# A change to a kernel

A Trainium2 kernel in raw Bass. Each change is traced through the code before it is run; then its result is given, and at the end why.

## The inputs

From the reference program:

~~~python
kernel_name = 'mk_vit_tower_postln_d1_tok_img256_r4_0518bb'
~~~

The reference program's inputs, by name, type and shape:

~~~text
x: float32 [16, 1, 1024, 64]
L0_tok_d_gamma_batched: float32 [1024, 1024]
L0_tok_Wq: float32 [64, 64]
L0_tok_bq: float32 [64]
L0_tok_Wk: float32 [64, 64]
L0_tok_bk: float32 [64]
L0_tok_Wv: float32 [64, 64]
L0_tok_bv: float32 [64]
L0_tok_Wo: float32 [64, 64]
L0_tok_bo: float32 [64]
L0_tok_prelu_a: float32 []
L0_attn_conv_w: float32 [64, 64, 5]
L0_attn_conv_b: float32 [64]
L0_attn_sqrt_beta: float32 [1, 1, 64]
L0_attn_ln_w: float32 [64]
L0_attn_ln_b: float32 [64]
L0_attn_q_w: float32 [64, 64]
L0_attn_q_b: float32 [64]
L0_attn_k_w: float32 [64, 64]
L0_attn_k_b: float32 [64]
L0_attn_v_w: float32 [64, 64]
L0_attn_v_b: float32 [64]
L0_attn_out_w: float32 [64, 64]
L0_attn_out_b: float32 [64]
L0_attn_gammas: float32 [8, 1, 1]
L0_ffn_router_w: float32 [32, 64]
L0_ffn_router_b: float32 [32]
L0_ffn_W1: float32 [32, 64, 16]
L0_ffn_b1: float32 [32, 16]
L0_ffn_W2: float32 [32, 16, 64]
L0_ffn_b2: float32 [32, 64]
~~~

## The kernel

This version passes the check below. Parts that the changes do not touch are left out, as marked.

~~~python
import math
from contextlib import ExitStack
import concourse.bass as bass
from concourse import mybir
ALU = mybir.AluOpType
ACT = mybir.ActivationFunctionType
AX = mybir.AxisListType
F32 = mybir.dt.float32
BF16 = mybir.dt.bfloat16
DS = bass.ds
P = 128
B, T, D = 16, 1024, 64
NB = T // P
H, DK = 8, 8
TAPS = 5
E, HID = 32, 16
KP = 96
NPART = 3
VW = DK + 1
G = 2
HP = H // G
NSTEP = B * HP
ORDER = (7, 0, 6, 1, 5, 2, 4, 3)
UNITS = [(g, qb) for g in range(G) for qb in ORDER]
NU = len(UNITS)
HEADW = sum(P * (qb + 1) for qb in range(NB))
OFF = [P * qb * (qb + 1) // 2 for qb in range(NB)]
LAG = 2
GROUPS = [(u, j, min(4, qb + 1 - j)) for u, (g, qb) in enumerate(UNITS) for j in range(0, qb + 1, 4)]
NG = len(GROUPS)
NQ = NU // 4
MASKED = -1e32
LN_FLOOR = math.log(1e-5)
def alone(eng, sem):
    eng.sem_inc(sem("passed"), 1)
def setup_phase(nc, a, st, hold):
    ident, identb, maskb, pos, gam = hold["ident"], hold["identb"], hold["maskb"], hold["pos"], hold["gam"]
    with ExitStack() as c:
        sb = lambda n, s, d=F32: c.enter_context(nc.sbuf_tensor(n, s, d))
        sem = lambda n: c.enter_context(nc.semaphore(n))
        maskf = sb("maskf", [P, P])
        e = sb("gam_exp", [P, 4, H])
        par = sb("par", [P, H, 2])
        loaded, ab, ex, ln, sp, stored, rc = (sem("set_" + n) for n in
                                              ("loaded", "abs", "exp", "ln", "sp", "stored", "rc"))
        conv = sem("set_conv")
        with nc.Block() as block:
            @block.sync
            def _(sp_):
                sp_.dma_start(ident[:], a["c_ident"]).then_inc(loaded, 16)
                sp_.dma_start(maskf[:], a["c_mask"]).then_inc(loaded, 16)
                sp_.dma_start(pos[:], a["c_pos"]).then_inc(loaded, 16)
                sp_.dma_start(gam[:], a["gammas"]).then_inc(loaded, 16)
                sp_.wait_ge(sp, 4)
                with sp_.Fori(0, B) as b:
                    for s in range(HP):
                        sp_.dma_start(st["par"][DS(b * HP + s, 1)].rearrange("a p g k -> (a p) g k"),
                                      par[:, s * G:(s + 1) * G, :]).then_inc(stored, 16)
                sp_.wait_ge(stored, 16 * NSTEP)
            @block.vector
            def _(dve):
# ... lines 62 to 68 left out
                dve.tensor_scalar(par[:, :, 0], e[:, 3], -1.0, None, ALU.mult).then_inc(sp, 1)
                dve.reciprocal(e[:, 0], e[:, 3]).then_inc(sp, 1)
                dve.wait_ge(sp, 3)
                dve.scalar_tensor_tensor(par[:, :, 1], e[:, 0], LN_FLOOR ** 2, e[:, 0], ALU.mult, ALU.mult).then_inc(sp, 1)
            @block.scalar
            def _(act):
                act.wait_ge(ab, 1)
                act.activation(e[:, 1], e[:, 0], ACT.Exp, scale=-1.0).then_inc(ex, 1)
                act.wait_ge(ex, 1)
                act.activation(e[:, 2], e[:, 1], ACT.Ln, bias=1.0).then_inc(ln, 1)
def token_phase(nc, a, st, hold):
    ident = hold["ident"]
    with ExitStack() as c:
        sb = lambda n, s, d=F32: c.enter_context(nc.sbuf_tensor(n, s, d))
        names = {}
        def sem(n):
            if n not in names:
                names[n] = c.enter_context(nc.semaphore("a_" + n))
            return names[n]
# ... lines 88 to 111 left out
        qk = sb("qk", [P, T])
# ... lines 113 to 115 left out
        p0, p1, p2, p3 = (c.enter_context(nc.psum_tensor(f"pa{i}", [P, T], F32)) for i in range(4))
# ... lines 117 to 141 left out
                            sp.dma_start(st["qk"][DS(b * D, D), w, r], part[w * D:(w + 1) * D, r, :]).then_inc(sem("qk_stored"), 16)
# ... lines 143 to 146 left out
            def _(pool):
                with pool.Fori(0, B) as b:
                    pool.wait_ge(sem("h1"), b + 1)
                    alone(pool, sem)
                    pool.tensor_copy(h1[:, :, 1, :], h1[:, :, 0, :]).then_inc(sem("h1_twice"), 1)
                    pool.wait_ge(sem("part0"), b + 1 + 1)
                    pool.tensor_tensor(rest[:], qk[:], part[:, 0, :], ALU.subtract).then_inc(sem("rest"), 1)
# ... lines 154 to 179 left out
                        dve.wait_ge(sem("scores"), NB * b + s + 1)
# ... lines 181 to 262 left out
                            last.then_inc(sem("scores"), 1)
# ... lines 264 to 302 left out
def attention_phase(nc, a, st, hold):
    ident, identb, maskb, pos = hold["ident"], hold["identb"], hold["maskb"], hold["pos"]
    with ExitStack() as c:
        sb = lambda n, s, d=F32: c.enter_context(nc.sbuf_tensor(n, s, d))
        names = {}
        def sem(n):
            if n not in names:
                names[n] = c.enter_context(nc.semaphore("b_" + n))
            return names[n]
        qs = [[sb(f"qs{p}{g}", [KP, T], BF16) for g in range(G)] for p in range(2)]
        ks = [[sb(f"ks{p}{g}", [KP, T], BF16) for g in range(G)] for p in range(2)]
        xe = [sb(f"xe{p}", [P, G, HEADW]) for p in range(2)]
        vals = [sb(f"vals{p}", [P, NB, G * VW]) for p in range(2)]
        par = [sb(f"par{p}", [P, G, 2]) for p in range(2)]
        NSC = 3
        behind = sb("behind", [P, NSC, T // 2 + 1])
        negmax = sb("negmax", [P, 2, NU])
        rtot = sb("rtot", [P, 2, NU])
        max2 = sb("max2", [P, 2, NU])
        pt = [sb(f"pt{i}", [P, 512]) for i in range(2)]
        ot = [sb(f"ot{i}", [P, 512]) for i in range(2)]
        o = sb("o", [P, G, NB, VW])
        s1 = [c.enter_context(nc.psum_tensor(f"s1_{i}", [P, T], F32)) for i in range(2)]
        s2 = c.enter_context(nc.psum_tensor("s2", [P, T], F32))
        tp = c.enter_context(nc.psum_tensor("tp", [P, 512], F32))
        op = c.enter_context(nc.psum_tensor("op", [P, 512], F32))
        POOL_ODD = lambda u: u % 2 == 0
        NODD = sum(not POOL_ODD(u) for u in range(NU))
        width = lambda u: P * (UNITS[u][1] + 1)
        def span(p, u, k0=0, k1=None):
            g, qb = UNITS[u]
            return xe[p][:, g, OFF[qb] + k0:OFF[qb] + (width(u) if k1 is None else k1)]
        def plane(p, u, odd):
            g, qb = UNITS[u]
            return xe[p][:, g, OFF[qb] + odd:OFF[qb] + width(u):2]
        def tail(u, shift):
            h = width(u) // 2
            return behind[:, u % NSC, T // 2 - h + shift:T // 2 + shift]
        def scores(pe, dst, p, u):
            g, qb = UNITS[u]
            w = width(u)
            q = qs[p][g][:, qb * P:(qb + 1) * P]
            for lo in range(0, w, 512):
                hi = min(lo + 512, w)
                pe.matmul(dst[:, lo:hi], q, ks[p][g][:, lo:hi], start=True, stop=hi < w)
            return pe.matmul(dst[:, w - P:w], identb[:], maskb[:], start=False, stop=True)
        def pe_front(pe, m, p, u, turn):
            g, qb = UNITS[u]
            if u % NB == 0:
                pe.wait_ge(sem(f"qk_loaded{g}{p}"), 32 * NPART * turn + 32 * NPART)
            if u >= 2 or not isinstance(m, int) or m > 0:
                pe.wait_ge(sem("exp1"), NU * m + u - 1)
            scores(pe, s1[u % 2], p, u).then_inc(sem("scores1"), 1)
        def pe_back_scores(pe, m, p, u):
            pe.wait_ge(sem("weighted"), NU * m + u + 1)
            scores(pe, s2, p, u).then_inc(sem("scores2"), 1)
        def pe_values(pe, m, p, k, turn):
            u, j0, n = GROUPS[k]
            g, qb = UNITS[u]
            pe.wait_ge(sem("exp2"), NG * m + k + 1)
            if k == 0:
                pe.wait_ge(sem(f"v_loaded{p}"), 32 * turn + 32)
            if j0 == 0 and u % 4 == 0:
                pe.wait_ge(sem("ot"), NQ * m + u // 4 + 1)
            for i in range(n):
                j = j0 + i
                last = pe.matmul(op[32 * i:32 * i + VW, (u % 4) * P:(u % 4 + 1) * P],
                                 vals[p][:, j, g * VW:(g + 1) * VW], pt[k % 2][:, i * P:(i + 1) * P],
                                 start=j0 == 0, stop=j + 4 > qb)
            last.then_inc(sem("products"), 1)
        def pe_back_products(pe, m, p, u, turn):
            for k, (gu, j0, n) in enumerate(GROUPS):
                if gu != u:
                    continue
                if j0 == 0:
                    pe.wait_ge(sem("shifted"), NU * m + u + 1)
                if k >= 1:
                    pe.wait_ge(sem("exp2"), NG * m + k)
                if j0 == 0 and (u == 0 or u % 4 == 2 and u > 4):
                    pe.wait_ge(sem("o"), NU * m + 4 * (u // 4) + 1)
                for i in range(n):
                    last = pe.transpose(tp[:, i * P:(i + 1) * P], span(p, u, (j0 + i) * P, (j0 + i + 1) * P), ident[:])
                last.then_inc(sem("transposed"), 1)
                if k >= 1:
                    pe_values(pe, m, p, k - 1, turn)
        def pe_out(pe, m, q):
            k = [i for i, (u, _, _) in enumerate(GROUPS) if u // 4 == q][-1]
            pe.wait_ge(sem("ot"), NQ * m + q + 1 + 1)
            done = [i for i, (u, _, _) in enumerate(GROUPS) if u <= min(4 * q + 5, NU - 1)][-1]
            pe.wait_ge(sem("exp2"), NG * m + done + 1)
            for i in range(4):
                last = pe.transpose(tp[:, i * P:(i + 1) * P], ot[q % 2][:, i * P:(i + 1) * P], ident[:])
            last.then_inc(sem("rows"), 1)
        def pe_step(pe, front, back, p, turn, bturn):
            for s in range(NU + LAG + 1):
                if back is not None and s - LAG >= 0 and s - LAG < NU:
                    u = s - LAG
                    pe_back_scores(pe, back, 1 - p, u)
                if front is not None and s < NU:
                    pe_front(pe, front, p, s, turn)
                u = s - LAG - 1
                if back is not None and 0 <= u < NU:
                    pe_back_products(pe, back, 1 - p, u, bturn)
                    if u % 4 == 1 and u > 4:
                        pe_out(pe, back, u // 4 - 1)
            if back is not None:
                pe_values(pe, back, 1 - p, NG - 1, bturn)
                pe_out(pe, back, NQ - 1)
        def act_step(act, front, back, p, turn, bturn):
            bp = 1 - p
            if back is not None:
                for g in range(G):
                    act.wait_ge(sem("clipped"), NU * back + NB * (g + 1))
                    act.activation(xe[bp][:, g, :], xe[bp][:, g, :], ACT.Sqrt).then_inc(sem("dist"), 1)
                for g in range(G):
                    act.wait_ge(sem("dist"), G * back + g + 1)
                    if g == 0:
                        act.wait_ge(sem(f"v_loaded{bp}"), 32 * bturn + 32)
                    act.activation(xe[bp][:, g, :], xe[bp][:, g, :], ACT.Exp, scale=par[bp][:, g, 0:1]).then_inc(sem("effect"), 1)
            for s in range(NU + LAG + 1):
                if front is not None and s < NU:
                    act.wait_ge(sem("negmax"), NU * front + s + 1)
                    act.activation(span(p, s), s1[s % 2][:, 0:width(s)], ACT.Exp, bias=negmax[:, p, s:s + 1]).then_inc(sem("exp1"), 1)
                u = s - LAG - 1
                if back is not None and 0 <= u < NU:
                    for k, (gu, j0, n) in enumerate(GROUPS):
                        if gu != u:
                            continue
                        act.wait_ge(sem("transposed"), NG * back + k + 1)
                        if k >= 2:
                            act.wait_ge(sem("products"), NG * back + k - 1)
                        act.activation(pt[k % 2][:, 0:n * P], tp[:, 0:n * P], ACT.Exp, scale=-1.0).then_inc(sem("exp2"), 1)
        def dve_out(dve, m, q):
            dve.wait_ge(sem("rows"), NQ * m + q + 1)
            if q == 0:
                dve.wait_ge(sem("o_stored"), 16 * m + 1)
            for i in range(4):
                g, qb = UNITS[4 * q + i]
                dve.tensor_reduce(o[:, g, qb, :], tp[:, i * P:(i + 1) * P].rearrange("p (j d) -> p d j", d=32)[:, 0:VW, 0:min(4, qb + 1)],
                                  AX.X, ALU.add).then_inc(sem("o"), 1)
        def dve_ot(dve, m, q):
            k = [i for i, (u, _, _) in enumerate(GROUPS) if u // 4 == q][-1]
            dve.wait_ge(sem("products"), NG * m + k + 1)
            dve.tensor_copy(ot[q % 2][:], op[:]).then_inc(sem("ot"), 1)
        def dve_step(dve, front, back, p, turn, bturn):
            bp = 1 - p
            for s in range(NU + LAG + 3):
                if front is not None and s < NU:
                    dve.wait_ge(sem("scores1"), NU * front + s + 1)
                    dve.tensor_reduce(negmax[:, p, s:s + 1], s1[s % 2][:, 0:width(s)], AX.X, ALU.max, negate=True).then_inc(sem("negmax"), 1)
                u = s - LAG
                if back is not None and 0 <= u < NU:
                    dve.wait_ge(sem("scores2"), NU * back + u + 1)
                    if u % NB == 0:
                        dve.wait_ge(sem("effect"), G * back + UNITS[u][0] + 1)
                    alone(dve, sem)
                    dve.tensor_tensor_reduce(out=span(bp, u), in0=span(bp, u), in1=s2[:, 0:width(u)], scale=1.0, scalar=-3.4e38,
                                             op0=ALU.mult, op1=ALU.max, accum_out=max2[:, bp, u:u + 1]).then_inc(sem("weighted"), 1)
                u = s - 1
                if front is not None and 0 <= u < NU:
                    w = width(u)
                    g, qb = UNITS[u]
                    dve.wait_ge(sem("exp1"), NU * front + u + 1)
                    x = xe[p][:, g, :]
                    hi = OFF[qb] + w - 1
                    lo = OFF[qb] - 1
                    odd = x[:, hi:lo if lo >= 0 else None:-2]
                    even = x[:, hi - 1:lo if lo >= 0 else None:-2]
                    t = tail(u, 0)[:, ::-1]
                    dve.tensor_tensor_scan(t, odd, even, 0.0, ALU.add, ALU.add).then_inc(sem("scan"), 1)
                    dve.wait_ge(sem("scan"), NU * front + u + 1)
                    dve.reciprocal(rtot[:, p, u:u + 1], tail(u, 0)[:, 0:1]).then_inc(sem("rtot"), 1)
                u = s - 2
                if front is not None and 0 <= u < NU:
                    w = width(u)
                    if not POOL_ODD(u):
                        dve.wait_ge(sem("added"), NU * front + u + 1)
                        dve.tensor_tensor(plane(p, u, 1), tail(u, 1), pos[:, T - w + 1:T:2], ALU.mult).then_inc(sem("far_odd"), 1)
                    if u == 0:
                        dve.wait_ge(sem(f"v_loaded{p}"), 32 * turn + 32)
                    dve.wait_ge(sem("rtot"), NU * front + u + 1)
                    if not POOL_ODD(u):
                        dve.wait_ge(sem("far_odd"), NODD * front + sum(not POOL_ODD(v) for v in range(u + 1)))
                    dve.wait_ge(sem("far"), NU * front + u + 1)
                    dve.tensor_scalar(span(p, u), span(p, u), rtot[:, p, u:u + 1], par[p][:, UNITS[u][0], 1:2],
                                      ALU.mult, ALU.min).then_inc(sem("clipped"), 1)
                u = s - LAG - 1
                if back is not None and 0 <= u < NU:
                    if u % 4 == 0 and u > 0:
                        dve_ot(dve, back, u // 4 - 1)
                    if u % 4 == 1 and u > 4:
                        dve_out(dve, back, u // 4 - 1)
            if back is not None:
                dve_ot(dve, back, NQ - 1)
                dve_out(dve, back, NQ - 1)
        def pool_step(pool, front, back, p, turn, bturn):
            bp = 1 - p
            for s in range(NU + LAG + 3):
                u = s - 1
                if front is not None and 0 <= u < NU:
                    pool.wait_ge(sem("scan"), NU * front + u + 1)
                    pool.tensor_tensor(plane(p, u, 0), tail(u, 1), plane(p, u, 1), ALU.add).then_inc(sem("added"), 1)
                    w = width(u)
                    pool.wait_ge(sem("added"), NU * front + u + 1)
                    if POOL_ODD(u):
                        pool.tensor_tensor(plane(p, u, 1), tail(u, 1), pos[:, T - w + 1:T:2], ALU.mult)
                    pool.tensor_tensor(plane(p, u, 0), plane(p, u, 0), pos[:, T - w:T:2], ALU.mult).then_inc(sem("far"), 1)
                u = s - LAG
                if back is not None and 0 <= u < NU:
                    pool.wait_ge(sem("weighted"), NU * back + u + 1 + 1)
                    alone(pool, sem)
                    pool.tensor_scalar(span(bp, u), span(bp, u), -1.0, max2[:, bp, u:u + 1], ALU.mult, ALU.add).then_inc(sem("shifted"), 1)
        def loads(sp, m, p, first=False):
            for g in range(G):
                if not first:
                    sp.wait_ge(sem("scores2"), m * NU - 2 * NU + NB * (g + 1))
                head = st["qk"][DS((m * G + g) * DK, DK)].rearrange("d w r t -> w r d t")
                for r in range(NPART):
                    to = slice(r * NPART * DK, (r + 1) * NPART * DK)
                    sp.dma_start(qs[p][g][to, :], head[0, r].unsqueeze(0).to_broadcast([NPART, DK, T])).then_inc(sem(f"qk_loaded{g}{p}"), 16)
                    sp.dma_start(ks[p][g][to, :], head[1]).then_inc(sem(f"qk_loaded{g}{p}"), 16)
            if not first:
                sp.wait_ge(sem("products"), m * NG - NG)
            sp.dma_start(vals[p][:], st["v"][DS(m, 1)].rearrange("a p n w -> (a p) n w")).then_inc(sem(f"v_loaded{p}"), 16)
            sp.dma_start(par[p][:], st["par"][DS(m, 1)].rearrange("a p g k -> (a p) g k")).then_inc(sem(f"v_loaded{p}"), 16)
        def store(sp, m):
            sp.wait_ge(sem("o"), NU * m + NU + 1)
            sp.dma_start(st["o"][DS(m, 1)].rearrange("a p w -> (a p) w"), o[:].rearrange("p g n d -> p (g n d)")).then_inc(sem("o_stored"), 16)
        def steps(eng, step):
            step(eng, 0, None, 0, 0, None)
            with eng.Fori(0, (NSTEP - 2) // 2) as i:
                step(eng, i * 2 + 1, i * 2, 1, i, i)
                step(eng, i * 2 + 2, i * 2 + 1, 0, i + 1, i)
            step(eng, NSTEP - 1, NSTEP - 2, 1, NSTEP // 2 - 1, NSTEP // 2 - 1)
            step(eng, None, NSTEP - 1, 0, None, NSTEP // 2 - 1)
        with nc.Block() as block:
            @block.sync
            def _(sp):
                sp.sem_inc(sem("o_stored"), 1)
                sp.wait_ge(sem("pads"), 4 * G)
                loads(sp, 0, 0, first=True)
                loads(sp, 1, 1, first=True)
                with sp.Fori(0, (NSTEP - 2) // 2) as i:
                    loads(sp, i * 2 + 2, 0)
                    store(sp, i * 2)
                    loads(sp, i * 2 + 3, 1)
                    store(sp, i * 2 + 1)
                store(sp, NSTEP - 2)
                store(sp, NSTEP - 1)
                sp.wait_ge(sem("o_stored"), 16 * NSTEP + 1)
            @block.gpsimd
            def _(pool):
                steps(pool, pool_step)
            @block.vector
            def _(dve):
                for p in range(2):
                    for g in range(G):
                        dve.memset(qs[p][g][D:KP, :], 0.0).then_inc(sem("pads"), 1)
                        dve.memset(ks[p][g][D:KP, :], 0.0).then_inc(sem("pads"), 1)
                dve.memset(op[:], 0.0).then_inc(sem("cleared"), 1)
                dve.memset(behind[:, :, T // 2:T // 2 + 1], 0.0).then_inc(sem("cleared"), 1)
                dve.sem_inc(sem("weighted"), 1)
                dve.sem_inc(sem("ot"), 1)
                dve.sem_inc(sem("o"), 1)
                steps(dve, dve_step)
            @block.scalar
            def _(act):
                steps(act, act_step)
            @block.tensor
            def _(pe):
                pe.wait_ge(sem("cleared"), 2)
                steps(pe, pe_step)
def channel_phase(nc, a, st, hold, out):
    ident = hold["ident"]
    with ExitStack() as c:
        sb = lambda n, s, d=F32: c.enter_context(nc.sbuf_tensor(n, s, d))
        names = {}
        def sem(n):
            if n not in names:
                names[n] = c.enter_context(nc.semaphore("c_" + n))
            return names[n]
        NC = E * HID // P
# ... lines 585 to 611 left out
        q0, q1, q2, q3 = (c.enter_context(nc.psum_tensor(f"pc{i}", [P, T], F32)) for i in range(4))
        half = lambda t, i: t[:, i * 512:(i + 1) * 512]
        blk = lambda t, i, w=P: t[:, i * w:(i + 1) * w]
        rows = lambda t: t.rearrange("p (n d) -> p n d", d=D)
# ... lines 616 to 636 left out
                sp.sem_inc(sem("stored"), 1)
# ... lines 638 to 644 left out
                    sp.dma_start(out[DS(b, 1)].rearrange("a (n p) d -> (a p) n d", p=P), y[:]).then_inc(sem("stored"), 16)
                sp.wait_ge(sem("stored"), 16 * B + 1)
# ... lines 647 to 694 left out
                    dve.wait_ge(sem("stored"), 16 * b + 1)
# ... lines 696 to 774 left out
def program(nc, a, out):
    st = {
        "par": nc.dram_tensor("step_par", [NSTEP, P, G, 2], F32).ap(),
        "h1": nc.dram_tensor("tok_rows", [B, P, NB, D], F32).ap(),
        "v": nc.dram_tensor("value_rows", [NSTEP, P, NB, G * VW], F32).ap(),
        "qk": nc.dram_tensor("qk_parts", [B * H * DK, 2, NPART, T], BF16).ap(),
        "o": nc.dram_tensor("attended_rows", [NSTEP, P, G * NB * VW], F32).ap(),
    }
    with ExitStack() as c:
        hold = {
            "ident": c.enter_context(nc.sbuf_tensor("ident", [P, P], F32)),
            "identb": c.enter_context(nc.sbuf_tensor("identb", [P, P], BF16)),
            "maskb": c.enter_context(nc.sbuf_tensor("maskb", [P, P], BF16)),
            "pos": c.enter_context(nc.sbuf_tensor("pos", [P, T], F32)),
            "gam": c.enter_context(nc.sbuf_tensor("gam", [P, H], F32)),
# ... lines 790 to 794 left out
def kernel(**inputs):
# ... lines 796 to 813 left out
    arrays = {
# ... lines 815 to 818 left out
        "bo_row": padded(KP, np.tile(tok["bo"], NB)),
        "cb_row": padded(KP, np.tile(att["conv_b"], NB)),
# ... lines 821 to 844 left out
    a = {n: nc.dram_tensor("in_" + n, x.shape, mybir.dt.from_np(x.dtype), kind="ExternalInput").ap() for n, x in arrays.items()}
    out = nc.dram_tensor("out_rows", (B, T, D), F32, kind="ExternalOutput").ap()
# ... lines 847 to 850 left out
~~~

## The check

Each version is built for the chip and then run in the instruction-level simulator with its race detector on. The run must end, and the outputs must be finite and agree with the reference within bounds. A version can fail by a data race, a semaphore race, a deadlock, NaN or inf, wrong values, a read of memory that it has not written, or a refusal by the build. The simulator fills memory that was never written with NaN and refuses most reads of bytes that still belong to an earlier tile.

## Change 1, to the kernel above

~~~diff
--- before.py
+++ after.py
@@ -1,4 +1,5 @@
 import math
+from collections import namedtuple
 from contextlib import ExitStack
 import concourse.bass as bass
 from concourse import mybir
@@ -24,13 +25,31 @@
 UNITS = [(g, qb) for g in range(G) for qb in ORDER]
 NU = len(UNITS)
 HEADW = sum(P * (qb + 1) for qb in range(NB))
-OFF = [P * qb * (qb + 1) // 2 for qb in range(NB)]
-LAG = 2
-GROUPS = [(u, j, min(4, qb + 1 - j)) for u, (g, qb) in enumerate(UNITS) for j in range(0, qb + 1, 4)]
-NG = len(GROUPS)
+WIDTH = [P * (qb + 1) for g, qb in UNITS]
+START = [sum(WIDTH[:u]) for u in range(NU)]
+TILES = [(u, j, min(4, qb + 1 - j)) for u, (g, qb) in enumerate(UNITS) for j in range(0, qb + 1, 4)]
+NT = len(TILES)
 NQ = NU // 4
+SCAN, CLIP = 1, 2
+SQRT_SLOT = 4
+EFFECT = NU + SQRT_SLOT
+WEIGH = EFFECT + 2
+SUM = WEIGH + 1
+NBEHIND = 4
 MASKED = -1e32
 LN_FLOOR = math.log(1e-5)
+Group = namedtuple("Group", "n p turn")
+def POOL_ODD(u):
+    return u % 2 == 0
+NODD = sum(not POOL_ODD(u) for u in range(NU))
+def first(m):
+    return isinstance(m.n, int) and m.n == 0
+def last(m):
+    return isinstance(m.n, int) and m.n == NSTEP - 1
+def tiles_of(u):
+    return [k for k, tile in enumerate(TILES) if tile[0] == u]
+def head(t, g):
+    return t[:, g * HEADW:(g + 1) * HEADW]
 def alone(eng, sem):
     eng.sem_inc(sem("passed"), 1)
 def setup_phase(nc, a, st, hold):
@@ -40,7 +59,7 @@
         sem = lambda n: c.enter_context(nc.semaphore(n))
         maskf = sb("maskf", [P, P])
         e = sb("gam_exp", [P, 4, H])
-        par = sb("par", [P, H, 2])
+        par = sb("par", [P, 2, H])
         loaded, ab, ex, ln, sp, stored, rc = (sem("set_" + n) for n in
                                               ("loaded", "abs", "exp", "ln", "sp", "stored", "rc"))
         conv = sem("set_conv")
@@ -54,9 +73,10 @@
                 sp_.wait_ge(sp, 4)
                 with sp_.Fori(0, B) as b:
                     for s in range(HP):
-                        sp_.dma_start(st["par"][DS(b * HP + s, 1)].rearrange("a p g k -> (a p) g k"),
-                                      par[:, s * G:(s + 1) * G, :]).then_inc(stored, 16)
-                sp_.wait_ge(stored, 16 * NSTEP)
+                        for k in range(2):
+                            sp_.dma_start(st["par"][DS(b * HP + s, 1), k].rearrange("a p g -> (a p) g"),
+                                          par[:, k, s * G:(s + 1) * G]).then_inc(stored, 16)
+                sp_.wait_ge(stored, 16 * 2 * NSTEP)
             @block.vector
             def _(dve):
                 dve.wait_ge(loaded, 64)
@@ -66,10 +86,10 @@
                 dve.wait_ge(ln, 1)
                 dve.scalar_tensor_tensor(e[:, 3], gam[:], 0.0, e[:, 2], ALU.max, ALU.add).then_inc(sp, 1)
                 dve.wait_ge(sp, 1)
-                dve.tensor_scalar(par[:, :, 0], e[:, 3], -1.0, None, ALU.mult).then_inc(sp, 1)
+                dve.tensor_scalar(par[:, 0], e[:, 3], -1.0, None, ALU.mult).then_inc(sp, 1)
                 dve.reciprocal(e[:, 0], e[:, 3]).then_inc(sp, 1)
                 dve.wait_ge(sp, 3)
-                dve.scalar_tensor_tensor(par[:, :, 1], e[:, 0], LN_FLOOR ** 2, e[:, 0], ALU.mult, ALU.mult).then_inc(sp, 1)
+                dve.scalar_tensor_tensor(par[:, 1], e[:, 0], LN_FLOOR ** 2, e[:, 0], ALU.mult, ALU.mult).then_inc(sp, 1)
             @block.scalar
             def _(act):
                 act.wait_ge(ab, 1)
@@ -311,14 +331,12 @@
             return names[n]
         qs = [[sb(f"qs{p}{g}", [KP, T], BF16) for g in range(G)] for p in range(2)]
         ks = [[sb(f"ks{p}{g}", [KP, T], BF16) for g in range(G)] for p in range(2)]
-        xe = [sb(f"xe{p}", [P, G, HEADW]) for p in range(2)]
+        xe = [sb(f"xe{p}", [P, G * HEADW]) for p in range(2)]
         vals = [sb(f"vals{p}", [P, NB, G * VW]) for p in range(2)]
-        par = [sb(f"par{p}", [P, G, 2]) for p in range(2)]
-        NSC = 3
-        behind = sb("behind", [P, NSC, T // 2 + 1])
-        negmax = sb("negmax", [P, 2, NU])
-        rtot = sb("rtot", [P, 2, NU])
-        max2 = sb("max2", [P, 2, NU])
+        limit = [sb(f"limit{p}", [P, G]) for p in range(2)]
+        rate = [sb(f"rate{p}", [P, G]) for p in range(2)]
+        negmax, rtot, max2 = sb("negmax", [P, 2, NU]), sb("rtot", [P, 2, NU]), sb("max2", [P, 2, NU])
+        behind = sb("behind", [P, NBEHIND, T // 2 + 1])
         pt = [sb(f"pt{i}", [P, 512]) for i in range(2)]
         ot = [sb(f"ot{i}", [P, 512]) for i in range(2)]
         o = sb("o", [P, G, NB, VW])
@@ -326,229 +344,242 @@
         s2 = c.enter_context(nc.psum_tensor("s2", [P, T], F32))
         tp = c.enter_context(nc.psum_tensor("tp", [P, 512], F32))
         op = c.enter_context(nc.psum_tensor("op", [P, 512], F32))
-        POOL_ODD = lambda u: u % 2 == 0
-        NODD = sum(not POOL_ODD(u) for u in range(NU))
-        width = lambda u: P * (UNITS[u][1] + 1)
-        def span(p, u, k0=0, k1=None):
+        def group(i, c):
+            if isinstance(i, int) and not 0 <= 2 * i + c < NSTEP:
+                return None
+            return Group(i * 2 + c, c % 2, i + c // 2)
+        def at(i, c, s, delay):
+            d, u = divmod(s - delay, NU)
+            return group(i, c + d), u
+        def span(m, u, k0=0, k1=None):
+            return xe[m.p][:, START[u] + k0:START[u] + (WIDTH[u] if k1 is None else k1)]
+        def plane(m, u, odd):
+            return xe[m.p][:, START[u] + odd:START[u] + WIDTH[u]:2]
+        def tail(u, shift):
+            h = WIDTH[u] // 2
+            return behind[:, u % NBEHIND, T // 2 - h + shift:T // 2 + shift]
+        def scores(pe, dst, m, u):
             g, qb = UNITS[u]
-            return xe[p][:, g, OFF[qb] + k0:OFF[qb] + (width(u) if k1 is None else k1)]
-        def plane(p, u, odd):
-            g, qb = UNITS[u]
-            return xe[p][:, g, OFF[qb] + odd:OFF[qb] + width(u):2]
-        def tail(u, shift):
-            h = width(u) // 2
-            return behind[:, u % NSC, T // 2 - h + shift:T // 2 + shift]
-        def scores(pe, dst, p, u):
-            g, qb = UNITS[u]
-            w = width(u)
-            q = qs[p][g][:, qb * P:(qb + 1) * P]
+            w = WIDTH[u]
+            q = qs[m.p][g][:, qb * P:(qb + 1) * P]
             for lo in range(0, w, 512):
                 hi = min(lo + 512, w)
-                pe.matmul(dst[:, lo:hi], q, ks[p][g][:, lo:hi], start=True, stop=hi < w)
+                pe.matmul(dst[:, lo:hi], q, ks[m.p][g][:, lo:hi], start=True, stop=hi < w)
             return pe.matmul(dst[:, w - P:w], identb[:], maskb[:], start=False, stop=True)
-        def pe_front(pe, m, p, u, turn):
+        def pe_front(pe, m, u):
+            if u % NB == 0:
+                pe.wait_ge(sem(f"qk_loaded{UNITS[u][0]}{m.p}"), m.turn * 32 * NPART + 32 * NPART)
+            if not first(m) or u >= 2:
+                pe.wait_ge(sem("exp1"), m.n * NU + u - 1)
+            scores(pe, s1[u % 2], m, u).then_inc(sem("scores1"), 1)
+        def pe_back(pe, m, u):
+            pe.wait_ge(sem("weighted"), m.n * NU + u + 1)
+            scores(pe, s2, m, u).then_inc(sem("scores2"), 1)
+        def pe_values(pe, m, k):
+            u, j0, n = TILES[k]
             g, qb = UNITS[u]
-            if u % NB == 0:
-                pe.wait_ge(sem(f"qk_loaded{g}{p}"), 32 * NPART * turn + 32 * NPART)
-            if u >= 2 or not isinstance(m, int) or m > 0:
-                pe.wait_ge(sem("exp1"), NU * m + u - 1)
-            scores(pe, s1[u % 2], p, u).then_inc(sem("scores1"), 1)
-        def pe_back_scores(pe, m, p, u):
-            pe.wait_ge(sem("weighted"), NU * m + u + 1)
-            scores(pe, s2, p, u).then_inc(sem("scores2"), 1)
-        def pe_values(pe, m, p, k, turn):
-            u, j0, n = GROUPS[k]
-            g, qb = UNITS[u]
-            pe.wait_ge(sem("exp2"), NG * m + k + 1)
+            pe.wait_ge(sem("exp2"), m.n * NT + k + 1)
             if k == 0:
-                pe.wait_ge(sem(f"v_loaded{p}"), 32 * turn + 32)
+                pe.wait_ge(sem(f"v_loaded{m.p}"), m.turn * 16 + 16)
             if j0 == 0 and u % 4 == 0:
-                pe.wait_ge(sem("ot"), NQ * m + u // 4 + 1)
+                pe.wait_ge(sem("ot"), m.n * NQ + u // 4 + 1)
             for i in range(n):
                 j = j0 + i
                 last = pe.matmul(op[32 * i:32 * i + VW, (u % 4) * P:(u % 4 + 1) * P],
-                                 vals[p][:, j, g * VW:(g + 1) * VW], pt[k % 2][:, i * P:(i + 1) * P],
+                                 vals[m.p][:, j, g * VW:(g + 1) * VW], pt[k % 2][:, i * P:(i + 1) * P],
                                  start=j0 == 0, stop=j + 4 > qb)
             last.then_inc(sem("products"), 1)
-        def pe_back_products(pe, m, p, u, turn):
-            for k, (gu, j0, n) in enumerate(GROUPS):
-                if gu != u:
-                    continue
-                if j0 == 0:
-                    pe.wait_ge(sem("shifted"), NU * m + u + 1)
-                if k >= 1:
-                    pe.wait_ge(sem("exp2"), NG * m + k)
-                if j0 == 0 and (u == 0 or u % 4 == 2 and u > 4):
-                    pe.wait_ge(sem("o"), NU * m + 4 * (u // 4) + 1)
+        def pe_transposes(pe, m, before, u):
+            pe.wait_ge(sem("shifted"), m.n * NU + u + 1)
+            if u % 4 == 2 and (u > 2 or not first(m)):
+                pe.wait_ge(sem("o"), m.n * NU + 4 * (u // 4) + 1)
+            for k in tiles_of(u):
+                _, j0, n = TILES[k]
+                if not first(m) or k > 0:
+                    pe.wait_ge(sem("exp2"), m.n * NT + k)
                 for i in range(n):
-                    last = pe.transpose(tp[:, i * P:(i + 1) * P], span(p, u, (j0 + i) * P, (j0 + i + 1) * P), ident[:])
+                    last = pe.transpose(tp[:, i * P:(i + 1) * P], span(m, u, (j0 + i) * P, (j0 + i + 1) * P), ident[:])
                 last.then_inc(sem("transposed"), 1)
-                if k >= 1:
-                    pe_values(pe, m, p, k - 1, turn)
-        def pe_out(pe, m, q):
-            k = [i for i, (u, _, _) in enumerate(GROUPS) if u // 4 == q][-1]
-            pe.wait_ge(sem("ot"), NQ * m + q + 1 + 1)
-            done = [i for i, (u, _, _) in enumerate(GROUPS) if u <= min(4 * q + 5, NU - 1)][-1]
-            pe.wait_ge(sem("exp2"), NG * m + done + 1)
+                if k > 0:
+                    pe_values(pe, m, k - 1)
+                elif before is not None:
+                    pe_values(pe, before, NT - 1)
+        def pe_rows(pe, m, q, read):
+            pe.wait_ge(sem("ot"), m.n * NQ + q + 1 + 1)
+            pe.wait_ge(sem("exp2"), m.n * NT + read)
             for i in range(4):
                 last = pe.transpose(tp[:, i * P:(i + 1) * P], ot[q % 2][:, i * P:(i + 1) * P], ident[:])
             last.then_inc(sem("rows"), 1)
-        def pe_step(pe, front, back, p, turn, bturn):
-            for s in range(NU + LAG + 1):
-                if back is not None and s - LAG >= 0 and s - LAG < NU:
-                    u = s - LAG
-                    pe_back_scores(pe, back, 1 - p, u)
-                if front is not None and s < NU:
-                    pe_front(pe, front, p, s, turn)
-                u = s - LAG - 1
-                if back is not None and 0 <= u < NU:
-                    pe_back_products(pe, back, 1 - p, u, bturn)
-                    if u % 4 == 1 and u > 4:
-                        pe_out(pe, back, u // 4 - 1)
-            if back is not None:
-                pe_values(pe, back, 1 - p, NG - 1, bturn)
-                pe_out(pe, back, NQ - 1)
-        def act_step(act, front, back, p, turn, bturn):
-            bp = 1 - p
-            if back is not None:
-                for g in range(G):
-                    act.wait_ge(sem("clipped"), NU * back + NB * (g + 1))
-                    act.activation(xe[bp][:, g, :], xe[bp][:, g, :], ACT.Sqrt).then_inc(sem("dist"), 1)
-                for g in range(G):
-                    act.wait_ge(sem("dist"), G * back + g + 1)
-                    if g == 0:
-                        act.wait_ge(sem(f"v_loaded{bp}"), 32 * bturn + 32)
-                    act.activation(xe[bp][:, g, :], xe[bp][:, g, :], ACT.Exp, scale=par[bp][:, g, 0:1]).then_inc(sem("effect"), 1)
-            for s in range(NU + LAG + 1):
-                if front is not None and s < NU:
-                    act.wait_ge(sem("negmax"), NU * front + s + 1)
-                    act.activation(span(p, s), s1[s % 2][:, 0:width(s)], ACT.Exp, bias=negmax[:, p, s:s + 1]).then_inc(sem("exp1"), 1)
-                u = s - LAG - 1
-                if back is not None and 0 <= u < NU:
-                    for k, (gu, j0, n) in enumerate(GROUPS):
-                        if gu != u:
-                            continue
-                        act.wait_ge(sem("transposed"), NG * back + k + 1)
-                        if k >= 2:
-                            act.wait_ge(sem("products"), NG * back + k - 1)
+        def pe_step(pe, i, c):
+            for s in range(NU):
+                m, u = at(i, c, s, 0)
+                if m:
+                    pe_front(pe, m, u)
+                m, u = at(i, c, s, WEIGH)
+                if m:
+                    pe_back(pe, m, u)
+                m, u = at(i, c, s, SUM)
+                before, _ = at(i, c, s, SUM + NU)
+                if m:
+                    pe_transposes(pe, m, before, u)
+                    if u % 4 == 1 and u > 1:
+                        pe_rows(pe, m, u // 4 - 1, tiles_of(u)[-1] + 1)
+                    elif u == 1 and before:
+                        pe_rows(pe, before, NQ - 1, NT + tiles_of(u)[-1] + 1)
+                elif before and last(before) and u == 0:
+                    pe_values(pe, before, NT - 1)
+                    pe_rows(pe, before, NQ - 1, NT)
+        def act_step(act, i, c):
+            for s in range(NU):
+                if s == SQRT_SLOT and group(i, c - 1):
+                    m = group(i, c - 1)
+                    for g in range(G):
+                        act.wait_ge(sem("clipped"), m.n * NU + NB * (g + 1))
+                        act.activation(head(xe[m.p], g), head(xe[m.p], g), ACT.Sqrt).then_inc(sem("dist"), 1)
+                m, u = at(i, c, s, EFFECT)
+                if m and u % 2 == 0:
+                    g = u // NB
+                    act.wait_ge(sem("dist"), m.n * G + g + 1)
+                    if u == 0:
+                        act.wait_ge(sem(f"rate_loaded{m.p}"), m.turn * 16 + 16)
+                    two = xe[m.p][:, START[u]:START[u + 1] + WIDTH[u + 1]]
+                    act.activation(two, two, ACT.Exp, scale=rate[m.p][:, g:g + 1]).then_inc(sem("effect"), 1)
+                m, u = at(i, c, s, 0)
+                if m:
+                    act.wait_ge(sem("negmax"), m.n * NU + u + 1)
+                    act.activation(span(m, u), s1[u % 2][:, 0:WIDTH[u]], ACT.Exp,
+                                   bias=negmax[:, m.p, u:u + 1]).then_inc(sem("exp1"), 1)
+                m, u = at(i, c, s, SUM)
+                if m:
+                    for k in tiles_of(u):
+                        n = TILES[k][2]
+                        act.wait_ge(sem("transposed"), m.n * NT + k + 1)
+                        if not first(m) or k >= 2:
+                            act.wait_ge(sem("products"), m.n * NT + k - 1)
                         act.activation(pt[k % 2][:, 0:n * P], tp[:, 0:n * P], ACT.Exp, scale=-1.0).then_inc(sem("exp2"), 1)
-        def dve_out(dve, m, q):
-            dve.wait_ge(sem("rows"), NQ * m + q + 1)
+        def dve_copy_products(dve, m, q):
+            dve.wait_ge(sem("products"), m.n * NT + tiles_of(4 * q + 3)[-1] + 1)
+            dve.tensor_copy(ot[q % 2][:], op[:]).then_inc(sem("ot"), 1)
+        def dve_rows(dve, m, q):
+            dve.wait_ge(sem("rows"), m.n * NQ + q + 1)
             if q == 0:
-                dve.wait_ge(sem("o_stored"), 16 * m + 1)
+                dve.wait_ge(sem("o_stored"), m.n * 16 + 1)
             for i in range(4):
                 g, qb = UNITS[4 * q + i]
                 dve.tensor_reduce(o[:, g, qb, :], tp[:, i * P:(i + 1) * P].rearrange("p (j d) -> p d j", d=32)[:, 0:VW, 0:min(4, qb + 1)],
                                   AX.X, ALU.add).then_inc(sem("o"), 1)
-        def dve_ot(dve, m, q):
-            k = [i for i, (u, _, _) in enumerate(GROUPS) if u // 4 == q][-1]
-            dve.wait_ge(sem("products"), NG * m + k + 1)
-            dve.tensor_copy(ot[q % 2][:], op[:]).then_inc(sem("ot"), 1)
-        def dve_step(dve, front, back, p, turn, bturn):
-            bp = 1 - p
-            for s in range(NU + LAG + 3):
-                if front is not None and s < NU:
-                    dve.wait_ge(sem("scores1"), NU * front + s + 1)
-                    dve.tensor_reduce(negmax[:, p, s:s + 1], s1[s % 2][:, 0:width(s)], AX.X, ALU.max, negate=True).then_inc(sem("negmax"), 1)
-                u = s - LAG
-                if back is not None and 0 <= u < NU:
-                    dve.wait_ge(sem("scores2"), NU * back + u + 1)
-                    if u % NB == 0:
-                        dve.wait_ge(sem("effect"), G * back + UNITS[u][0] + 1)
+        def dve_step(dve, i, c):
+            for s in range(NU):
+                m, u = at(i, c, s, 0)
+                if m:
+                    dve.wait_ge(sem("scores1"), m.n * NU + u + 1)
+                    dve.tensor_reduce(negmax[:, m.p, u:u + 1], s1[u % 2][:, 0:WIDTH[u]], AX.X, ALU.max,
+                                      negate=True).then_inc(sem("negmax"), 1)
+                m, u = at(i, c, s, WEIGH)
+                if m:
+                    dve.wait_ge(sem("effect"), m.n * (NU // 2) + u // 2 + 1)
+                    dve.wait_ge(sem("scores2"), m.n * NU + u + 1)
                     alone(dve, sem)
-                    dve.tensor_tensor_reduce(out=span(bp, u), in0=span(bp, u), in1=s2[:, 0:width(u)], scale=1.0, scalar=-3.4e38,
-                                             op0=ALU.mult, op1=ALU.max, accum_out=max2[:, bp, u:u + 1]).then_inc(sem("weighted"), 1)
-                u = s - 1
-                if front is not None and 0 <= u < NU:
-                    w = width(u)
-                    g, qb = UNITS[u]
-                    dve.wait_ge(sem("exp1"), NU * front + u + 1)
-                    x = xe[p][:, g, :]
-                    hi = OFF[qb] + w - 1
-                    lo = OFF[qb] - 1
-                    odd = x[:, hi:lo if lo >= 0 else None:-2]
-                    even = x[:, hi - 1:lo if lo >= 0 else None:-2]
-                    t = tail(u, 0)[:, ::-1]
-                    dve.tensor_tensor_scan(t, odd, even, 0.0, ALU.add, ALU.add).then_inc(sem("scan"), 1)
-                    dve.wait_ge(sem("scan"), NU * front + u + 1)
-                    dve.reciprocal(rtot[:, p, u:u + 1], tail(u, 0)[:, 0:1]).then_inc(sem("rtot"), 1)
-                u = s - 2
-                if front is not None and 0 <= u < NU:
-                    w = width(u)
+                    dve.tensor_tensor_reduce(out=span(m, u), in0=span(m, u), in1=s2[:, 0:WIDTH[u]], scale=1.0, scalar=-3.4e38,
+                                             op0=ALU.mult, op1=ALU.max, accum_out=max2[:, m.p, u:u + 1]).then_inc(sem("weighted"), 1)
+                scanned, u = at(i, c, s, SCAN)
+                if scanned:
+                    dve.wait_ge(sem("exp1"), scanned.n * NU + u + 1)
+                    dve.tensor_tensor_scan(tail(u, 0)[:, ::-1], plane(scanned, u, 1)[:, ::-1], plane(scanned, u, 0)[:, ::-1],
+                                           0.0, ALU.add, ALU.add).then_inc(sem("scan"), 1)
+                m, u = at(i, c, s, CLIP)
+                if m:
                     if not POOL_ODD(u):
-                        dve.wait_ge(sem("added"), NU * front + u + 1)
-                        dve.tensor_tensor(plane(p, u, 1), tail(u, 1), pos[:, T - w + 1:T:2], ALU.mult).then_inc(sem("far_odd"), 1)
+                        dve.wait_ge(sem("added"), m.n * NU + u + 1)
+                        dve.tensor_tensor(plane(m, u, 1), tail(u, 1), pos[:, T - WIDTH[u] + 1:T:2], ALU.mult).then_inc(sem("far_odd"), 1)
                     if u == 0:
-                        dve.wait_ge(sem(f"v_loaded{p}"), 32 * turn + 32)
-                    dve.wait_ge(sem("rtot"), NU * front + u + 1)
+                        dve.wait_ge(sem(f"limit_loaded{m.p}"), m.turn * 16 + 16)
+                    dve.wait_ge(sem("rtot"), m.n * NU + u + 1)
                     if not POOL_ODD(u):
-                        dve.wait_ge(sem("far_odd"), NODD * front + sum(not POOL_ODD(v) for v in range(u + 1)))
-                    dve.wait_ge(sem("far"), NU * front + u + 1)
-                    dve.tensor_scalar(span(p, u), span(p, u), rtot[:, p, u:u + 1], par[p][:, UNITS[u][0], 1:2],
+                        dve.wait_ge(sem("far_odd"), m.n * NODD + sum(not POOL_ODD(v) for v in range(u + 1)))
+                    dve.wait_ge(sem("far"), m.n * NU + u + 1)
+                    dve.tensor_scalar(span(m, u), span(m, u), rtot[:, m.p, u:u + 1], limit[m.p][:, UNITS[u][0]:UNITS[u][0] + 1],
                                       ALU.mult, ALU.min).then_inc(sem("clipped"), 1)
-                u = s - LAG - 1
-                if back is not None and 0 <= u < NU:
-                    if u % 4 == 0 and u > 0:
-                        dve_ot(dve, back, u // 4 - 1)
-                    if u % 4 == 1 and u > 4:
-                        dve_out(dve, back, u // 4 - 1)
-            if back is not None:
-                dve_ot(dve, back, NQ - 1)
-                dve_out(dve, back, NQ - 1)
-        def pool_step(pool, front, back, p, turn, bturn):
-            bp = 1 - p
-            for s in range(NU + LAG + 3):
-                u = s - 1
-                if front is not None and 0 <= u < NU:
-                    pool.wait_ge(sem("scan"), NU * front + u + 1)
-                    pool.tensor_tensor(plane(p, u, 0), tail(u, 1), plane(p, u, 1), ALU.add).then_inc(sem("added"), 1)
-                    w = width(u)
-                    pool.wait_ge(sem("added"), NU * front + u + 1)
+                if scanned:
+                    u = (s - SCAN) % NU
+                    dve.wait_ge(sem("scan"), scanned.n * NU + u + 1)
+                    dve.reciprocal(rtot[:, scanned.p, u:u + 1], tail(u, 0)[:, 0:1]).then_inc(sem("rtot"), 1)
+                m, u = at(i, c, s, SUM)
+                before, _ = at(i, c, s, SUM + NU)
+                if u == 0 and before:
+                    dve_copy_products(dve, before, NQ - 1)
+                elif u % 4 == 0 and u > 0 and m:
+                    dve_copy_products(dve, m, u // 4 - 1)
+                if u == 1 and before:
+                    dve_rows(dve, before, NQ - 1)
+                elif u % 4 == 1 and u > 1 and m:
+                    dve_rows(dve, m, u // 4 - 1)
+        def pool_step(pool, i, c):
+            for s in range(NU):
+                m, u = at(i, c, s, WEIGH)
+                if m:
+                    pool.wait_ge(sem("weighted"), m.n * NU + u + 1 + 1)
+                    alone(pool, sem)
+                    pool.tensor_scalar(span(m, u), span(m, u), -1.0, max2[:, m.p, u:u + 1], ALU.mult, ALU.add).then_inc(sem("shifted"), 1)
+                m, u = at(i, c, s, SCAN)
+                if m:
+                    pool.wait_ge(sem("scan"), m.n * NU + u + 1)
+                    pool.tensor_tensor(plane(m, u, 0), tail(u, 1), plane(m, u, 1), ALU.add).then_inc(sem("added"), 1)
+                    pool.wait_ge(sem("added"), m.n * NU + u + 1)
                     if POOL_ODD(u):
-                        pool.tensor_tensor(plane(p, u, 1), tail(u, 1), pos[:, T - w + 1:T:2], ALU.mult)
-                    pool.tensor_tensor(plane(p, u, 0), plane(p, u, 0), pos[:, T - w:T:2], ALU.mult).then_inc(sem("far"), 1)
-                u = s - LAG
-                if back is not None and 0 <= u < NU:
-                    pool.wait_ge(sem("weighted"), NU * back + u + 1 + 1)
-                    alone(pool, sem)
-                    pool.tensor_scalar(span(bp, u), span(bp, u), -1.0, max2[:, bp, u:u + 1], ALU.mult, ALU.add).then_inc(sem("shifted"), 1)
-        def loads(sp, m, p, first=False):
-            for g in range(G):
-                if not first:
-                    sp.wait_ge(sem("scores2"), m * NU - 2 * NU + NB * (g + 1))
-                head = st["qk"][DS((m * G + g) * DK, DK)].rearrange("d w r t -> w r d t")
-                for r in range(NPART):
-                    to = slice(r * NPART * DK, (r + 1) * NPART * DK)
-                    sp.dma_start(qs[p][g][to, :], head[0, r].unsqueeze(0).to_broadcast([NPART, DK, T])).then_inc(sem(f"qk_loaded{g}{p}"), 16)
-                    sp.dma_start(ks[p][g][to, :], head[1]).then_inc(sem(f"qk_loaded{g}{p}"), 16)
-            if not first:
-                sp.wait_ge(sem("products"), m * NG - NG)
-            sp.dma_start(vals[p][:], st["v"][DS(m, 1)].rearrange("a p n w -> (a p) n w")).then_inc(sem(f"v_loaded{p}"), 16)
-            sp.dma_start(par[p][:], st["par"][DS(m, 1)].rearrange("a p g k -> (a p) g k")).then_inc(sem(f"v_loaded{p}"), 16)
-        def store(sp, m):
-            sp.wait_ge(sem("o"), NU * m + NU + 1)
-            sp.dma_start(st["o"][DS(m, 1)].rearrange("a p w -> (a p) w"), o[:].rearrange("p g n d -> p (g n d)")).then_inc(sem("o_stored"), 16)
+                        pool.tensor_tensor(plane(m, u, 1), tail(u, 1), pos[:, T - WIDTH[u] + 1:T:2], ALU.mult)
+                    pool.tensor_tensor(plane(m, u, 0), plane(m, u, 0), pos[:, T - WIDTH[u]:T:2], ALU.mult).then_inc(sem("far"), 1)
+        def load_qk(sp, m, g):
+            heads = st["qk"][DS((m.n * G + g) * DK, DK)].rearrange("d w r t -> w r d t")
+            for r in range(NPART):
+                to = slice(r * NPART * DK, (r + 1) * NPART * DK)
+                sp.dma_start(qs[m.p][g][to, :], heads[0, r].unsqueeze(0).to_broadcast([NPART, DK, T])).then_inc(sem(f"qk_loaded{g}{m.p}"), 16)
+                sp.dma_start(ks[m.p][g][to, :], heads[1]).then_inc(sem(f"qk_loaded{g}{m.p}"), 16)
+        def load_limit(sp, m):
+            sp.dma_start(limit[m.p][:], st["par"][DS(m.n, 1), 1].rearrange("a p g -> (a p) g")).then_inc(sem(f"limit_loaded{m.p}"), 16)
+        def load_rate(sp, m):
+            sp.dma_start(rate[m.p][:], st["par"][DS(m.n, 1), 0].rearrange("a p g -> (a p) g")).then_inc(sem(f"rate_loaded{m.p}"), 16)
+        def load_values(sp, m):
+            sp.dma_start(vals[m.p][:], st["v"][DS(m.n, 1)].rearrange("a p n w -> (a p) n w")).then_inc(sem(f"v_loaded{m.p}"), 16)
+        def sp_step(sp, i, c):
+            old, before, m, following = (group(i, c + d) for d in (-2, -1, 0, 1))
+            if following and before:
+                sp.wait_ge(sem("clipped"), before.n * NU + NU)
+                load_limit(sp, following)
+            if old and m:
+                sp.wait_ge(sem("scores2"), old.n * NU + NU)
+                load_qk(sp, m, 1)
+                sp.wait_ge(sem("effect"), old.n * (NU // 2) + NU // 2)
+                load_rate(sp, m)
+                sp.wait_ge(sem("products"), old.n * NT + NT)
+                load_values(sp, m)
+            if old:
+                sp.wait_ge(sem("o"), old.n * NU + NU + 1)
+                sp.dma_start(st["o"][DS(old.n, 1)].rearrange("a p w -> (a p) w"), o[:].rearrange("p g n d -> p (g n d)")).then_inc(sem("o_stored"), 16)
+            if following and before:
+                sp.wait_ge(sem("scores2"), before.n * NU + NB)
+                load_qk(sp, following, 0)
         def steps(eng, step):
-            step(eng, 0, None, 0, 0, None)
-            with eng.Fori(0, (NSTEP - 2) // 2) as i:
-                step(eng, i * 2 + 1, i * 2, 1, i, i)
-                step(eng, i * 2 + 2, i * 2 + 1, 0, i + 1, i)
-            step(eng, NSTEP - 1, NSTEP - 2, 1, NSTEP // 2 - 1, NSTEP // 2 - 1)
-            step(eng, None, NSTEP - 1, 0, None, NSTEP // 2 - 1)
+            step(eng, 0, 0)
+            step(eng, 0, 1)
+            with eng.Fori(0, (NSTEP - 4) // 2) as i:
+                step(eng, i, 2)
+                step(eng, i, 3)
+            for m in range(NSTEP - 2, NSTEP + 2):
+                step(eng, m // 2, m % 2)
         with nc.Block() as block:
             @block.sync
             def _(sp):
                 sp.sem_inc(sem("o_stored"), 1)
                 sp.wait_ge(sem("pads"), 4 * G)
-                loads(sp, 0, 0, first=True)
-                loads(sp, 1, 1, first=True)
-                with sp.Fori(0, (NSTEP - 2) // 2) as i:
-                    loads(sp, i * 2 + 2, 0)
-                    store(sp, i * 2)
-                    loads(sp, i * 2 + 3, 1)
-                    store(sp, i * 2 + 1)
-                store(sp, NSTEP - 2)
-                store(sp, NSTEP - 1)
+                for n in range(2):
+                    m = group(0, n)
+                    for g in range(G):
+                        load_qk(sp, m, g)
+                    load_limit(sp, m)
+                    load_rate(sp, m)
+                    load_values(sp, m)
+                steps(sp, sp_step)
                 sp.wait_ge(sem("o_stored"), 16 * NSTEP + 1)
             @block.gpsimd
             def _(pool):
@@ -774,7 +805,7 @@
     return slice(n * P, (n + 1) * P)
 def program(nc, a, out):
     st = {
-        "par": nc.dram_tensor("step_par", [NSTEP, P, G, 2], F32).ap(),
+        "par": nc.dram_tensor("step_par", [NSTEP, 2, P, G], F32).ap(),
         "h1": nc.dram_tensor("tok_rows", [B, P, NB, D], F32).ap(),
         "v": nc.dram_tensor("value_rows", [NSTEP, P, NB, G * VW], F32).ap(),
         "qk": nc.dram_tensor("qk_parts", [B * H * DK, 2, NPART, T], BF16).ap(),
~~~

### Trace

1. The hunks, in order.
 - Globals: `OFF`, `LAG`, `GROUPS` and `NG` go. `WIDTH`, `START`, `TILES`, `NT`, the slot delays, `NBEHIND`, `Group`, `first`, `last`, `tiles_of` and `head` come.
 - Setup: `par` becomes [P, 2, H], with two small DMAs per step and a `stored` total of 16 * 2 * NSTEP.
 - Attention buffers: `xe` is flat and in unit order, `par` splits into `limit` and `rate`, and `behind` has 4 slots.
 - Attention code: every step function takes (i, c), and all but `sp_step` walk 16 slots in which up to three groups overlap. Effect is done by pairs of units. SP loads are split, with the new semaphores `limit_loaded*` and `rate_loaded*`.
 - `steps`: 2 peeled, a loop, 4 peeled. DRAM `step_par` becomes [NSTEP, 2, P, G].

2. Numbers: NU=16, NSTEP=64, NT=24 (tiles per unit 2,1,2,1,2,1,2,1, twice), NQ=4. Delays: EFFECT=20, WEIGH=22, SUM=23. Steps run 0, 1, then the loop i=0..29 with c=2,3 (2..61), then 62..65. All 66 are covered once. SUM of group 63, unit 15 falls at 1008+15+23=1046 = step 65, slot 6, so the tail fits.

3. Does `at` pick valid groups? At c=2, s=7, SUM gives divmod(-16,16)=(-1,0): group 2i+1. `before` gives (-2,0): group 2i, at least 0. At s<7, `before` is group(i,-1), an expression of -1 for i=0. It is used only for u 0 or 1, and there u is 9..15, so no instruction takes it. Negative c: group(32,-1) is n=63, p=1, turn=31, correct. In steps 0 and 1 i is int, so missing groups are None. `first(m)` is false for group 0 in the loop, but only units 9..15 run there, where the waits are valid anyway.

4. Names. `last` is a local in `pe_values`, `pe_transposes` and `pe_rows`. In `pe_step` it is never assigned, so `last(before)` reaches the global. `load_qk` uses `heads`. The parameter `c` does not capture the ExitStack, because `sem` closes over the outer one. Part of `kernel` and `program` is left out, so a use of a removed global there cannot be seen.

5. Layout of `xe`. START[8] = 4608 = HEADW, so `head(t, g)` covers eight units. `plane(m,u,1)[:, ::-1]` starts at START+WIDTH-1 and steps -2. The old `odd` started at OFF+w-1 with step -2, so the elements match. Even matches likewise. `two` covers adjacent units of one head, so `rate[:, g:g+1]` is right for both.

6. Overwrite of `xe` by exp1. Group m, unit u is written at slot 16m+u. Group m-2's transposes of the same span sit at 16(m-2)+u+23 = 16m+u-9. Act waits `transposed` for those tiles in that slot before its exp2, nine slots ahead of the exp1. Pool's write precedes them through `shifted`. Ordered.

7. `behind`: scan(u+4) at slot u+5 overwrites the tail of u. Its readers are Pool (`far` waited in clip(u), slot u+2), the DVE product (`far_odd` waited there) and the reciprocal (`rtot` waited there). 16 % 4 = 0 keeps the slots continuous across groups. The zero column is memset for all four.

8. Moved reciprocal: could clip read a stale `rtot`? Clip(s-2) waits `rtot` n*16+u+1, raised in the slot before. The moved reciprocal waits `scan` first. At the end, step 64, slot 1 has `scanned` None and clips unit 15; its reciprocal ran at slot 0. It holds.

9. PSUM `s1`: front waits `exp1` 16n+u-1, so unit u-2 is consumed; for u=0 that is unit 14 of the group before. `s2`: `weighted` starts at 1, so 16n+u+1 means every earlier unit has been read; DVE waits `scores2`.

10. PSUM `tp`: tile k waits `exp2` 24n+k. Rows q run after unit 4q+5, waiting `exp2` through that unit's last tile. The next transposes, u = 6, 10, 14, wait `o` 16n+5, 16n+9, 16n+13. Rows 3 of the group before run after the new unit 1, with read = 24+3; then u=2 waits `o` 16n+1, all 16 earlier reductions plus the initial one. Group 0 skips it rightly, since no rows exist.

11. PSUM `op` and `pt`. Values for u%4==0 wait `ot` 4n+u//4+1, all earlier copies plus the initial one. Act's exp2 for k=0 waits `products` 24n-1 (old tile 22 done, same parity), k=1 waits 24n. `pe_values(before, 23)` comes right after transposes 0 and before transposes 1, so k=1 is not starved. `ot[q % 2]`: rows q-2 were awaited by DVE before copy q.

12. Deadlock, a middle slot. PE front(s) needs exp1(s-2). DVE negmax(s) needs PE's first act of the slot. DVE weigh needs effect from Act slot s-2 or earlier, and scores2 of the slot, which needs only the previous weigh. Pool shift follows weigh, then needs scan(s-1), which DVE issues next. DVE clip(s-2) needs Pool's slot s-1. PE transposes(s-23) need the shift from slot s-1. Act's exp1(s) needs only negmax(s), then exp2 follows. DVE's copy at the slot end needs values that PE issues after the first tile; PE's second values need that copy, and DVE waits for nothing later. Rows need the copy of the slot before and this slot's exp2. Sqrt at slot 4 needs clips finished at slot 1. No cycle.

13. SP in step n.
 - Clipped of n-1 (slot 1), then limit of n+1, used at slot 2 of the next step.
 - Scores2 of n-2 (slot 5), then qk head 1 of n, used by PE at slot 8.
 - Effect of n-2 (slot 2), then rate; products (slot 7), then values.
 - `o` of n-2 (slot 8), store.
 - Scores2 of n-1 unit 7 (slot 13), then qk head 0 of n+1.
 Each wait precedes every use that depends on it. DVE rows 0 of n-1 (slot 12) wait `o_stored` 16(n-1)+1, met by the store at slot 8. Groups 0 and 1 are preloaded; group 2 gets limit and head 0 in step 1, the rest in step 2.

14. Semaphore sharing. The Trainium skill's page on DMA bandwidth and descriptors warns that two in-flight DMAs sharing a semaphore can meet a lower wait early. `limit_loaded{p}`, `rate_loaded{p}` and `v_loaded{p}` carry one DMA per turn, the next issued only after the consumers. `qk_loaded` waits for the full six of a turn, and the next turn follows `scores2`. `stored` waits for the total of 128 DMAs.

15. Parameters: `par[:, 0]` is the negative rate and `par[:, 1]` the limit. SP sends k to `step_par[.., k]`; `load_rate` takes 0, `load_limit` 1. [1,P,G] rearranges to [P,G]. Correct.

16. End: step 65, slot 7 has m None and `before`=63. PE does values 23, then rows waiting `ot` 252+5. DVE copies at slot 7 and reduces at slot 8. Group 63's store follows in SP's step 65, and the final wait of 16*64+1 is reachable.

17. Weighing. No fault was found. The riskiest new access is group m's exp1 into the `xe` span that group m-2 used nine slots before; `act.wait_ge(sem("transposed"), m.n * NT + k + 1)` closes it. What remains is the builder's handling of the reversed stepped slice and of the unused negative expression. The forecast is a pass.

Verdict before the run: it passes the check (chance of passing: 86 in 100).

### Result

The version passed the check.

## Why change 1 passed

A near version deadlocked:

~~~text
DeadlockException: Deadlock detected!
simulate(): machine quiescent with 35 timeline(s) still parked — deadlock:
  core 0 I-1069: parked on SemWait { wait: SyncWait { sync_type: semaphore, id: 166, ant_name: Some("b_weighted"), wait_mode: sem_ge_imm, wait_value: Some(8), wait_reg: None }, receive_overhead_ns: 8 }
  core 0 I-2100: parked on SemWait { wait: SyncWait { sync_type: semaphore, id: 171, ant_name: Some("b_scores1"), wait_mode: sem_ge_imm, wait_value: Some(29), wait_reg: None }, receive_overhead_ns: 7 }
[cut]
~~~

From that version to this one:

~~~diff
--- before.py
+++ after.py
@@ -505,6 +505,6 @@
                     dve.wait_ge(sem("scan"), scanned.n * NU + u + 1)
                     dve.reciprocal(rtot[:, scanned.p, u:u + 1], tail(u, 0)[:, 0:1]).then_inc(sem("rtot"), 1)
-                m, u = at(i, c, s, SUM + 1)
-                before, _ = at(i, c, s, SUM + 1 + NU)
+                m, u = at(i, c, s, SUM)
+                before, _ = at(i, c, s, SUM + NU)
                 if u == 0 and before:
                     dve_copy_products(dve, before, NQ - 1)
~~~

The tightest place is a wait between PE and DVE inside one slot. `pe_transposes` issues values one tile late. In unit 4, after tile 7 it runs values 6, which open a new quarter of `op` and wait `ot` for m.n * NQ + u // 4 + 1. For group 0 that is 2, while the start gives only 1, so copy 0 must come first. Copy 0 needs `products` 6, which values 5 deliver just before, in the same slot.

`m, u = at(i, c, s, SUM)` in `dve_step` puts that copy at the end of DVE's slot 27, counted from group 0's start, before the next `scores1` wait.

With `SUM + 1` the copy falls in slot 28, behind DVE's wait for front scores. That wait is 1 * 16 + 12 + 1 = 29, as the message prints for `b_scores1`. PE issues those scores only after values 6. The printed `b_weighted` 8 fits Pool's wait for group 0, unit 6 (6 + 1 + 1), whose weighing sits behind the same DVE wait. PE's own parked `ot` wait is likely; the printed part does not show it.

The rule comes from the code: each engine meets its waits in program order, so a copy needed in one slot cannot sit behind a wait fed by PE's next slot.

On a chip. No chip run of this version is shown, and a pass in the simulator leaves that open.

The trace in hindsight. The forecast was right. Step 12 decided it: "DVE's copy at the slot end needs values that PE issues after the first tile; PE's second values need that copy". That is the exact edge the near version breaks. Steps 10 and 11 give the counts around it, and they recount correctly. Step 17 named the `xe` reuse, nine slots apart, as the riskiest access; the near version shows that the slot of the `op` copy had no spare slot. The pass settles its two open doubts, the reversed stepped slice and the unused negative group expression. It also settles step 4's reservation about the left-out lines of `kernel` and `program`, as far as the check reaches.

To carry over. When a kernel is rescheduled into fixed slots over several in-order engines, take each wait that one engine meets in the middle of a slot and check that its producer is issued before that producer's first wait on the next slot's work.
